# A change to a kernel

A Trainium2 kernel in raw Bass. Each change is traced through the code before it is run; then its result is given, and at the end why.

## The inputs

From the reference program:

~~~python
kernel_name = 'mk_gnn_preln_d4_gnn_r64_3d1b52'
~~~

The reference program's inputs, by name, type and shape:

~~~text
x: float32 [100000, 64]
src: int32 [50000]
dst: int32 [50000]
edge_attr_64: float32 [50000, 64]
L0_gnn_W3: float32 [128, 64]
L0_gnn_b3: float32 [128]
L0_gnn_W4: float32 [64, 128]
L0_gnn_b4: float32 [64]
L1_gnn_W: float32 [64, 64]
L1_gnn_b: float32 [64]
L1_gnn_eps: float32 []
L2_gnn_attn_w: float32 [1, 128]
L2_gnn_temp: float32 [9]
~~~

## The kernel

This version passes the check below. Parts that the changes do not touch are left out, as marked.

~~~python
_N, _E, _D = 100000, 50000, 64
def _build(nc, x, src, dst, edge_attr, W3, b3, W4, b4, W1, b1, eps, attn_w, temp, out):
    import math
    from contextlib import ExitStack
    import concourse.bass as bass
    from concourse import mybir
    f32, f16, i32 = mybir.dt.float32, mybir.dt.float16, mybir.dt.int32
    ALU = mybir.AluOpType
    ACT = mybir.ActivationFunctionType
    AXX = mybir.AxisListType.X
    ds = bass.ds
    P = 128
    N, E, D = _N, _E, _D
    HID = W3.shape[0]
    CH = 14
    NCH = 28
    COLS = CH * NCH
    EP = P * COLS
    assert EP >= E and NCH % 2 == 0
    LASTP = E - (P - 1) * COLS
    assert 0 < LASTP <= COLS
    FC = COLS
    XC = COLS + 2
    AW = D + 3
    REG = EP + 1
    ZERO = EP
    TILE = P * CH
    NT = -(-N // TILE)
    assert NT % 2 == 0
    LOB = 1024
    NHI = -(-N // LOB)
    PAD = 1 << 20
    BIG = 1 << 22
    NEG = -1e38
    LN_EPS = 1e-5
    LEAK = 0.01
# ... lines 37 to 40 left out
    ctx = ExitStack()
    with ctx:
        def sb(name, shape, dt=f32):
            return ctx.enter_context(nc.sbuf_tensor(name, shape, dt))
        def sem(name):
            return ctx.enter_context(nc.semaphore(name))
        def dram(name, shape, dt=f32):
            return nc.dram_tensor(name, shape, dt, kind="Internal").ap()
        tab_a = dram("tab_a", [N + EP, D])
        tab_b = dram("tab_b", [N + EP, D])
        tab_c = dram("tab_c", [N + EP, D])
        tab_d = dram("tab_d", [N + REG, AW])
        tab_e = dram("tab_e", [N + REG, D])
# ... lines 54 to 58 left out
        X = sb("X", [P, XC, D])
# ... lines 60 to 76 left out
        after = sb("after", [P, COLS])
        dinv = sb("dinv", [P, XC])
# ... lines 79 to 91 left out
        F_DST, F_SEAT, F_TAB, F_SEAT_W, F_TAB_W, F_OUT = range(6)
# ... lines 93 to 99 left out
        w3T = sb("w3T", [P, HID])
        w4T = sb("w4T", [HID, D])
        w1T = sb("w1T", [P, D])
        b3c = sb("b3c", [HID, 1])
        b4b = sb("b4b", [P, D])
        b1b = sb("b1b", [P, D])
        eps1 = sb("eps1", [P, 1])
        attn = sb("attn", [P, 2 * D])
        tempb = sb("tempb", [P, K2 + 1])
        mixb = sb("mixb", [P, K3 + 1])
# ... lines 110 to 112 left out
        G = sb("G", [P, 2, CH, AW])
# ... lines 114 to 116 left out
        xin = sb("xin", [P, 2, CH, D])
        own = xin
        SL = 2 * CH * D
# ... lines 120 to 123 left out
        U = shared[0:HID, 0:SL].rearrange("p (h q n) -> p h q n", h=2, q=CH // 2)
        ea = shared[:, SL:2 * SL].rearrange("p (s j f) -> p s j f", s=2, j=CH)
        DT = shared[:, 2 * SL:2 * SL + 2 * P].rearrange("p (a b) -> p a b", a=2)
        ET = shared[:, 2 * SL + 2 * P:2 * SL + 4 * P].rearrange("p (a b) -> p a b", a=2)
        carry = sb("carry", [P, AW])
        agg = sb("agg", [P, CH, D])
# ... lines 130 to 132 left out
        rowsA = sb("rowsA", [P, CH, D])
        rowsB = sb("rowsB", [P, CH, D])
        rowsC = sb("rowsC", [P, CH, D])
        rowsD = sb("rowsD", [P, CH, AW])
        rowsE = sb("rowsE", [P, CH, D])
        hT = sb("hT", [P, CH // 2, P])
# ... lines 139 to 143 left out
        FR = sb("FR", [P, 2, AW])
        fown = sb("fown", [P, 2, D])
        TF = sb("TF", [P, P + 1])
        IT = sb("IT", [P, P])
        MF = sb("MF", [P, P + 1])
# ... lines 149 to 152 left out
        iota16 = half[:, 0:LOB]
        hot_lo = half[:, LOB:3 * LOB].rearrange("p (a b) -> p a b", a=2)
        hot_hi = half[:, 3 * LOB:3 * LOB + 2 * P].rearrange("p (a b) -> p a b", a=2)
        iotaN = lookI[:, :, 3].bitcast(i32)
        placeI = idxC
        TR = ctx.enter_context(nc.psum_tensor("TR", [P, 1024], f32))
        HP = ctx.enter_context(nc.psum_tensor("HP", [P, 4, 512], f32))
        MI = ctx.enter_context(nc.psum_tensor("MI", [P, 512], f32))
        HI = HP[:, 0:2, :]
        iotas = sem("iotas")
        cleared = sem("cleared")
# ... lines 164 to 167 left out
        dve_step = sem("dve_step")
# ... lines 169 to 189 left out
        x_loaded = [sem("x_loaded0"), sem("x_loaded1")]
        out_stored = [sem("out_stored0"), sem("out_stored1")]
        rows_ready = sem("rows_ready")
        stored = {k: sem(f"stored_{k}") for k in "abcde"}
        var_ready = sem("var_ready")
        sd_ready = sem("sd_ready")
        dif_ready = sem("dif_ready")
        exp_ready = sem("exp_ready")
        mixed_ready = sem("mixed_ready")
        rowsT_ready = sem("rowsT_ready")
        rowsT_copied = sem("rowsT_copied")
        hid_ready = sem("hid_ready")
        hid_copied = sem("hid_copied")
        conv_ready = sem("conv_ready")
        to_turn = sem("to_turn")
        turned = sem("turned")
        f_gathered = sem("f_gathered")
        f_ready = sem("f_ready")
        f_stored = sem("f_stored")
        step_done = sem("step_done")
        final_ready = [sem("final_ready0"), sem("final_ready1")]
# ... lines 211 to 213 left out
        class Reached:
            def __init__(self, eng, name):
                self.eng, self.reg = eng, eng.alloc_register(name)
                eng.reg_mov(self.reg, 0)
            def more(self, n):
                self.eng.reg_add(self.reg, self.reg, n)
                return self.reg
            def skip(self, n):
                self.eng.reg_add(self.reg, self.reg, n)
        sp_waited, pool_waited, pe_waited = sem("sp_waited"), sem("pool_waited"), sem("pe_waited")
        def cols(t, c, n=CH):
            return t[:, ds(c * n, n)]
        def seats(table, first, c):
            return table[first:first + EP, :].rearrange("(p j) f -> p j f", p=P)[:, ds(c * CH, CH), :]
        def nodes(table, first):
            return table[ds(first, TILE), :].rearrange("(p j) f -> p j f", p=P)
        def wide(t, n=D):
            return t.unsqueeze(2).to_broadcast([t.shape[0], t.shape[1], n])
        def flat_rows(t, R):
            return t.unsqueeze(1).to_broadcast([P, R, t.shape[1]])
        TILES = [t * TILE for t in range(NT - 1)] + [N - TILE]
        block = ctx.enter_context(nc.Block())
        @block.sync
        def _(sp):
            r_used = [Reached(sp, f"sp_used{s}") for s in (0, 1)]
# ... lines 239 to 246 left out
            for t, v in ((b4b, b4), (b1b, b1), (tempb, temp)):
                sp.dma_start(t[:, :], v.unsqueeze(0).to_broadcast([P, t.shape[1]])).then_inc(loaded, 16)
            sp.dma_start(eps1[:, :], eps.unsqueeze(0).to_broadcast([P, 1])).then_inc(loaded, 16)
            sp.dma_start(attn[:, :], attn_w.to_broadcast([P, 2 * D])).then_inc(loaded, 16)
            sp.wait_ge(cleared, 1)
            B = P - 1
# ... lines 253 to 274 left out
            with sp.Fori(0, NT // 2 - 1) as i:
                for s in (0, 1):
                    sp.wait_ge(out_stored[s], r_out[s].reg)
                    sp.sem_inc(sp_waited, 1)
                    r_out[s].skip(16)
                    sp.dma_start(xin[:, s, :, :], nodes(x, (2 * i + s) * TILE)).then_inc(x_loaded[s], 16)
            for s in (0, 1):
                sp.wait_ge(out_stored[s], r_out[s].reg)
                sp.sem_inc(sp_waited, 1)
                r_out[s].skip(16)
                sp.dma_start(xin[:, s, :, :], nodes(x, TILES[NT - 2 + s])).then_inc(x_loaded[s], 16)
            for s in (0, 1):
                sp.wait_ge(out_stored[s], r_out[s].reg)
                sp.sem_inc(sp_waited, 1)
            r_fs = Reached(sp, "sp_fs")
            r_st = {k: Reached(sp, f"sp_stored_{k}") for k in "abc"}
            for k, t in (("a", tab_a), ("b", tab_b), ("c", tab_c)):
                if k == "c":
                    sp.wait_ge(ea_padded, 32)
                sp.wait_ge(stored[k], r_st[k].more(16 * (NCH + NT)))
                sp.sem_inc(sp_waited, 1)
                sp.wait_ge(f_stored, r_fs.more(16))
                sp.sem_inc(sp_waited, 1)
                with sp.Fori(0, NCH // 2) as i:
                    for s in (0, 1):
                        c = 2 * i + s
                        sp.wait_ge(used[s], r_used[s].reg)
                        sp.sem_inc(sp_waited, 1)
                        r_used[s].skip(1)
# ... lines 304 to 314 left out
        def _(pool):
# ... lines 316 to 328 left out
            def last_row(table):
                pool.reg_add(bound, zero, table.shape[0] - 1)
            def gather(to, table, index, s):
                pool.indirect_dma_start(to, None, table, bass.IndirectOffsetOnAxis(ap=index, axis=0),
                                        bounds_check=bound, oob_is_err=False).then_inc(s, 16)
            def scatter(table, index, frm, s):
                pool.indirect_dma_start(table, bass.IndirectOffsetOnAxis(ap=index, axis=0), frm, None,
                                        bounds_check=bound, oob_is_err=False).then_inc(s, 16)
# ... lines 337 to 407 left out
            def sweep(table, idx, W, done=gathered):
                with pool.Fori(0, NCH // 2) as i:
                    for s in (0, 1):
                        pool.wait_ge(used[s], r_used[s].reg)
                        pool.sem_inc(pool_waited, 1)
                        r_used[s].skip(1)
                        pool.wait_ge(raw_stored[s], r_raw[s].reg)
                        pool.sem_inc(pool_waited, 1)
                        r_raw[s].skip(16)
                        pool.tensor_copy(idxs[:, s, :], cols(idx, 2 * i + s)).then_inc(pool_step, 1)
                        pool.wait_ge(pool_step, r_step.more(1))
                        pool.sem_inc(pool_waited, 1)
                        last_row(table)
                        for j in range(CH):
                            gather(G[:, s, j, 0:W], table, idxs[:, s, j:j + 1], done[s])
            def front_sums(table, col, W):
                for s in (0, 1):
                    pool.wait_ge(raw_stored[s], r_raw[s].reg)
                    pool.sem_inc(pool_waited, 1)
                last_row(table)
                gather(FR[:, 0, 0:W], table, fidx[:, col:col + 1], f_gathered)
            def front_rows(table, col, frm):
                pool.wait_ge(f_ready, r_fr.more(1))
                pool.sem_inc(pool_waited, 1)
                last_row(table)
                scatter(table, fidx[:, col:col + 1], frm, f_stored)
                pool.wait_ge(f_stored, r_fs.more(16))
                pool.sem_inc(pool_waited, 1)
            r_fs.skip(0)
            r_stored = {k: Reached(pool, f"pool_stored_{k}") for k in "abcde"}
            front_rows(tab_a, F_TAB_W, rowsA[:, 0, :])
            pool.wait_ge(stored["a"], r_stored["a"].more(16 * (NCH + NT)))
            pool.sem_inc(pool_waited, 1)
            sweep(tab_a, idxA, D)
            front_sums(raw, F_SEAT, D)
            front_rows(tab_b, F_TAB_W, rowsB[:, 0, :])
            pool.wait_ge(stored["b"], r_stored["b"].more(16 * (NCH + NT)))
            pool.sem_inc(pool_waited, 1)
            sweep(tab_b, idxA, D)
            front_sums(raw, F_SEAT, D)
            front_rows(tab_c, F_TAB_W, rowsC[:, 0, :])
            pool.wait_ge(stored["c"], r_stored["c"].more(16 * (NCH + NT)))
            pool.sem_inc(pool_waited, 1)
            sweep(tab_c, idxA, D)
            front_sums(raw, F_SEAT, D)
            front_rows(tab_d, F_TAB_W, rowsD[:, 0, :])
            pool.wait_ge(stored["d"], r_stored["d"].more(16 * (NCH + NT)))
            pool.sem_inc(pool_waited, 1)
            pool.wait_ge(zeros_stored, 64)
            pool.wait_ge(step_done, r_sd.more(1))
# ... lines 458 to 465 left out
                front_sums(tab_d, F_TAB, AW)
                front_rows(tab_d, F_TAB_W, FR[:, 0, :])
            front_rows(tab_e, F_TAB_W, rowsE[:, 0, :])
            pool.wait_ge(stored["e"], r_stored["e"].more(16 * (NCH + NT)))
            pool.sem_inc(pool_waited, 1)
            pool.wait_ge(step_done, r_sd.more(1))
            pool.sem_inc(pool_waited, 1)
# ... lines 473 to 481 left out
            for s in (0, 1):
                pool.wait_ge(out_stored[s], 16 * NT // 2)
            r_fin = [Reached(pool, f"pool_fin{s}") for s in (0, 1)]
            last_row(out)
            with pool.Fori(0, NCH // 2) as i:
                for s in (0, 1):
                    pool.wait_ge(final_ready[s], r_fin[s].more(1))
                    pool.sem_inc(pool_waited, 1)
                    pool.wait_ge(scattered[s], r_sc[s].reg)
                    pool.sem_inc(pool_waited, 1)
                    r_sc[s].skip(16 * CH)
# ... lines 493 to 499 left out
            for s in (0, 1):
                pool.wait_ge(scattered[s], r_sc[s].reg)
                pool.sem_inc(pool_waited, 1)
            pool.wait_ge(final_stored, 16)
            pool.wait_ge(look_stored, 16)
        @block.scalar
        def _(act):
# ... lines 507 to 512 left out
            def root(R):
                act.wait_ge(var_ready, r_var.more(1))
                nc.scalar.activation(lnw[:, 4, 0:R], lnw[:, 3, 0:R], ACT.Sqrt, bias=lneps[:, 0:1],
                                     scale=1.0 / D).then_inc(sd_ready, 1)
            def turn_copy(R):
                act.wait_ge(rowsT_ready, r_rt.more(1))
                q = R // 2
                for a, b in ((0, min(q, 4)), (4, q)):
                    if b > a:
                        last = nc.scalar.activation(hT[:, a:b, :].rearrange("p a b -> p (a b)"),
                                                    TR[:, a * P:b * P], ACT.Copy)
                last.then_inc(rowsT_copied, 1)
            def hidden(R):
                turn_copy(R)
                act.wait_ge(hid_ready, r_hid.more(1))
                q = R // 2
                for h in (0, 1):
                    for g, (a, b) in enumerate(((0, min(q, 4)), (4, q))):
                        if b > a:
                            last = nc.scalar.activation(U[:, h, a:b, :].rearrange("p a b -> p (a b)"),
                                                        HP[:, 2 * h + g, 0:(b - a) * P], ACT.Relu,
                                                        bias=b3c[:, 0:1])
                last.then_inc(hid_copied, 1)
            def store_rows(to, frm, s):
                act.wait_ge(rows_ready, r_rows.more(1))
                act.dma_start(to, frm).then_inc(s, 16)
            def store_raw(to, s, W):
                act.wait_ge(raw_ready, r_raw.more(1))
                act.dma_start(to, G[:, s, :, 0:W]).then_inc(raw_stored[s], 16)
            def exps():
                act.wait_ge(dif_ready, r_dif.more(1))
                nc.scalar.activation(expd[:, :], dif[:, :], ACT.Exp).then_inc(exp_ready, 1)
# ... lines 545 to 552 left out
                root(CH)
                store_rows(seats(tab_a, N, c), rowsA[:, :, :], stored["a"])
            root(2)
            def dense(s, first):
                root(CH)
                store_rows(nodes(tab_a, first), rowsA[:, :, :], stored["a"])
                hidden(CH)
                store_rows(nodes(tab_b, first), rowsB[:, :, :], stored["b"])
                root(CH)
                store_rows(nodes(tab_c, first), rowsC[:, :, :], stored["c"])
                turn_copy(CH)
                root(CH)
                store_rows(nodes(tab_d, first), rowsD[:, :, :], stored["d"])
                root(CH)
                store_rows(nodes(tab_e, first), rowsE[:, :, :], stored["e"])
                store_rows(nodes(out, first), xin[:, s, :, :], out_stored[s])
            with act.Fori(0, NT // 2 - 1) as i:
                for s in (0, 1):
                    dense(s, (2 * i + s) * TILE)
            dense(0, TILES[NT - 2])
            act.wait_ge(out_stored[0], 16 * NT // 2)
            dense(1, TILES[NT - 1])
            with act.Fori(0, NCH // 2) as i:
                for s in (0, 1):
                    store_raw(seats(raw, 0, 2 * i + s), s, D)
# ... lines 578 to 614 left out
        def _(pe):
# ... lines 616 to 619 left out
            r_turn = Reached(pe, "pe_turn")
            r_hot = Reached(pe, "pe_hot")
            r_hu = Reached(pe, "pe_hu")
            def turn(rows, R):
                for q in range(R // 2):
                    last = nc.tensor.transpose(TR[:, q * P:(q + 1) * P],
                                               rows[:, 2 * q:2 * q + 2, :].rearrange("p a b -> p (a b)"),
                                               ident[:, :])
                last.then_inc(rowsT_ready, 1)
                pe.wait_ge(rowsT_copied, r_rt.more(1))
                pe.sem_inc(pe_waited, 1)
            def hidden(rows, R):
                turn(rows, R)
                q = R // 2
                for h in (0, 1):
                    for g, (a, b) in enumerate(((0, min(q, 4)), (4, q))):
                        if b > a:
                            last = nc.tensor.matmul(HP[:, 2 * h + g, 0:(b - a) * P],
                                                    w3T[h * D:(h + 1) * D, :],
                                                    hT[h * D:(h + 1) * D, a:b, :].rearrange("p a b -> p (a b)"),
                                                    start=True, stop=True)
                last.then_inc(hid_ready, 1)
                pe.wait_ge(hid_copied, r_hid.more(1))
                pe.sem_inc(pe_waited, 1)
                for r in range(R):
                    last = nc.tensor.matmul(TR[:, r * D:(r + 1) * D], U[:, r % 2, r // 2, :], w4T[:, :],
                                            start=True, stop=True)
                last.then_inc(conv_ready, 1)
            def linear(rows, R):
                turn(rows, R)
                for r in range(R):
                    h = r % 2
                    at = h * 512 + r // 2 * D
                    last = nc.tensor.matmul(TR[:, at:at + D], hT[h * D:(h + 1) * D, r // 2, :],
                                            w1T[h * D:(h + 1) * D, :], start=True, stop=True)
                last.then_inc(conv_ready, 1)
            def turn_one(to, frm, n):
                pe.wait_ge(to_turn, r_turn.more(1))
                pe.sem_inc(pe_waited, 1)
                nc.tensor.transpose(to, frm, ident[0:n, 0:n]).then_inc(turned, 1)
            pe.wait_ge(iotas, 1)
            pe.wait_ge(loaded, 16 * 20)
# ... lines 662 to 670 left out
            with pe.Fori(0, NCH):
                pe.wait_ge(hist_used, r_hu.reg)
                pe.sem_inc(pe_waited, 1)
                r_hu.skip(1)
                for j in range(CH):
                    pe.wait_ge(hot_ready, r_hot.more(1))
                    pe.sem_inc(pe_waited, 1)
                    for h in (0, 1):
                        last = nc.tensor.matmul(HI[0:NHI, h, :], hot_hi[:, j % 2, 0:NHI],
                                                hot_lo[:, j % 2, h * 512:(h + 1) * 512],
                                                start=(j == 0), stop=(j == CH - 1))
                    last.then_inc(hot_used, 1)
            pe.wait_ge(wcopied, 1)
            r_rows.skip(NCH)
            with pe.Fori(0, NT):
                pe.wait_ge(rows_ready, r_rows.more(1))
                pe.sem_inc(pe_waited, 1)
                hidden(rowsA, CH)
                r_rows.skip(5)
                pe.wait_ge(mixed_ready, r_mix.more(1))
                pe.sem_inc(pe_waited, 1)
                linear(agg, CH)
            def carry_turns(W):
                turn_one(MI[0:W, 0:P], carry[:, 0:W], P)
                turn_one(MI[:, 128:128 + W], IT[0:W, :], W)
            with pe.Fori(0, NCH):
                pe.wait_ge(mixed_ready, r_mix.more(1))
                pe.sem_inc(pe_waited, 1)
                hidden(agg, CH)
            carry_turns(D)
            pe.wait_ge(mixed_ready, r_mix.more(1))
            pe.sem_inc(pe_waited, 1)
            hidden(agg, 2)
            carry_turns(D)
            with pe.Fori(0, NCH):
                pe.wait_ge(mixed_ready, r_mix.more(1))
                pe.sem_inc(pe_waited, 1)
                linear(agg, CH)
            carry_turns(D)
            pe.wait_ge(mixed_ready, r_mix.more(1))
            pe.sem_inc(pe_waited, 1)
            linear(agg, 2)
            def spread_turns():
                turn_one(MI[0:1, 0:P], fm[:, 0:1], P)
                turn_one(MI[:, 128:129], row[:, 1, 0:P], 1)
# ... lines 716 to 725 left out
        def _(dve):
# ... lines 727 to 741 left out
            def nth():
                steps[0] += 1
                return steps[0]
            def fresh():
                dve.sem_clear(dve_step)
                steps[0] = 0
# ... lines 748 to 794 left out
            def at_front(to, arr):
                v.tensor_tensor(tmpA[:, :], front[:, :], arr, ALU.mult).then_inc(dve_step, 1)
                dve.wait_ge(dve_step, nth())
                v.tensor_reduce(to, tmpA[:, :], AXX, ALU.add).then_inc(dve_step, 1)
                dve.wait_ge(dve_step, nth())
# ... lines 800 to 826 left out
            dve.wait_ge(weightsT, 1)
            v.tensor_copy(w3T[:, :], TR[:, 0:P])
            v.tensor_copy(w4T[:, :], TR[:, P:P + D])
            v.tensor_copy(w1T[:, :], TR[:, 2 * P:2 * P + D]).then_inc(dve_step, 1)
            dve.wait_ge(dve_step, nth())
            dve.sem_inc(wcopied, 1)
            def to_pe():
                dve.sem_inc(to_turn, 1)
                dve.wait_ge(turned, r_turned.more(1))
# ... lines 836 to 841 left out
            to_pe()
            v.tensor_copy(allcT[:, :], MI[:, 0:P]).then_inc(dve_step, 1)
            dve.wait_ge(dve_step, nth())
            to_pe()
            v.tensor_copy(noendT[:, :], MI[0:1, 0:P]).then_inc(dve_step, 1)
            dve.wait_ge(dve_step, nth())
            v.memset(row[:, :, :], 0.0)
# ... lines 849 to 854 left out
            to_pe()
            v.tensor_tensor_scan(row[:, 0, 1:P + 1], allcT[0:1, :], MI[0:1, 0:P], 0.0, ALU.mult, ALU.add).then_inc(dve_step, 1)
            dve.wait_ge(dve_step, nth())
            v.tensor_tensor(row[:, 1, 0:P], row[:, 0, 0:P], c0T[0:1, :], ALU.mult).then_inc(dve_step, 1)
            dve.wait_ge(dve_step, nth())
            to_pe()
            v.tensor_copy(fm[:, 1:2], MI[:, 128:129]).then_inc(dve_step, 1)
            dve.wait_ge(dve_step, nth())
            v.scalar_tensor_tensor(tmpA[:, :], front[:, :], fm[:, 1:2], tmpA[:, :], ALU.mult, ALU.add).then_inc(dve_step, 1)
# ... lines 864 to 915 left out
            def norm(xr, to, R):
                m_sum, m_dif, m2, var, sd, rs = (lnw[:, k, 0:R] for k in range(6))
                for r in range(R):
                    last = v.bn_stats(st[:, r, :], xr[:, r, :])
                last.then_inc(dve_step, 1)
                dve.wait_ge(dve_step, nth())
                v.tensor_tensor(m_sum, st[:, 0:R, 1], st[:, 0:R, 4], ALU.add)
                v.tensor_tensor(m2, st[:, 0:R, 2], st[:, 0:R, 5], ALU.add)
                v.tensor_tensor(m_dif, st[:, 0:R, 1], st[:, 0:R, 4], ALU.subtract).then_inc(dve_step, 1)
                dve.wait_ge(dve_step, nth())
                v.tensor_tensor(m_dif, m_dif, m_dif, ALU.mult).then_inc(dve_step, 1)
                dve.wait_ge(dve_step, nth())
                v.scalar_tensor_tensor(var, m_dif, D / 4.0, m2, ALU.mult, ALU.add).then_inc(dve_step, 1)
                dve.wait_ge(dve_step, nth())
                dve.sem_inc(var_ready, 1)
                v.scalar_tensor_tensor(xm[:, 0:R, :], wide(m_sum), -0.5, xr, ALU.mult, ALU.add)
                dve.wait_ge(sd_ready, r_sd.more(1))
                v.reciprocal(rs, sd).then_inc(dve_step, 1)
                dve.wait_ge(dve_step, nth())
                v.scalar_tensor_tensor(to, xm[:, 0:R, :], 0.0, wide(rs), ALU.max, ALU.mult).then_inc(dve_step, 1)
                dve.wait_ge(dve_step, nth())
            def xcols(c):
                return X[:, ds(c * CH, CH), :]
            def attention_row(to, xr, R):
                for k in (0, 1):
                    v.tensor_tensor(xm[:, 0:R, :], to[:, :, 0:D], flat_rows(attn[:, k * D:(k + 1) * D], R),
                                    ALU.mult).then_inc(dve_step, 1)
                    dve.wait_ge(dve_step, nth())
                    v.tensor_reduce(to[:, :, D + k:D + k + 1], xm[:, 0:R, :], AXX, ALU.add).then_inc(dve_step, 1)
                    dve.wait_ge(dve_step, nth())
                v.scalar_tensor_tensor(xr, to[:, :, 0:D], tempb[:, 0:1], xr, ALU.mult, ALU.add).then_inc(dve_step, 1)
                dve.wait_ge(dve_step, nth())
            def stage_a(xr, dv, R, ready):
                norm(xr, rowsA[:, 0:R, :], R)
                v.tensor_tensor(rowsA[:, 0:R, :], rowsA[:, 0:R, :], wide(dv), ALU.mult).then_inc(dve_step, 1)
                dve.wait_ge(dve_step, nth())
                dve.sem_inc(ready, 1)
# ... lines 953 to 956 left out
            with dve.Fori(0, NCH) as c:
                fresh()
                v.tensor_copy(chn[:, 0, :], dinv[:, ds(c * CH, CH)]).then_inc(dve_step, 1)
                dve.wait_ge(dve_step, nth())
                dve.wait_ge(stored["a"], r_stored["a"].reg)
                r_stored["a"].skip(16)
                stage_a(xcols(c), chn[:, 0, :], CH, rows_ready)
            dve.wait_ge(stored["a"], r_stored["a"].reg)
            stage_a(X[:, FC:XC, :], dinv[:, FC:XC], 2, f_ready)
            dve.wait_ge(f_stored, r_fs.more(16))
            v.tensor_copy(fown[:, :, :], rowsA[:, 0:2, :]).then_inc(dve_step, 1)
            dve.wait_ge(dve_step, nth())
            def dense(s):
                xs = xin[:, s, :, :]
                conv = TR[:, 0:CH * D].rearrange("p (a b) -> p a b", b=D)
                dve.wait_ge(x_loaded[s], r_xl[s].more(16))
                dve.wait_ge(stored["a"], r_stored["a"].reg)
                r_stored["a"].skip(16)
                norm(xs, rowsA[:, :, :], CH)
                dve.sem_inc(rows_ready, 1)
                dve.wait_ge(stored["b"], r_stored["b"].reg)
                r_stored["b"].skip(16)
                dve.wait_ge(conv_ready, r_conv.more(1))
                v.tensor_copy(rowsB[:, :, :], conv)
                v.tensor_tensor(agg[:, :, :], conv, flat_rows(b4b[:, :], CH), ALU.add).then_inc(dve_step, 1)
                dve.wait_ge(dve_step, nth())
                dve.sem_inc(rows_ready, 1)
                v.tensor_tensor(xs, xs, agg[:, :, :], ALU.add).then_inc(dve_step, 1)
                dve.wait_ge(dve_step, nth())
                dve.wait_ge(stored["c"], r_stored["c"].reg)
                r_stored["c"].skip(16)
                norm(xs, rowsC[:, :, :], CH)
                dve.sem_inc(rows_ready, 1)
                v.tensor_scalar(agg[:, :, :], rowsC[:, :, :], eps1[:, 0:1], None, ALU.mult).then_inc(dve_step, 1)
                dve.wait_ge(dve_step, nth())
                dve.sem_inc(mixed_ready, 1)
                stage_d(xs, CH, rows_ready)
                dve.wait_ge(stored["e"], r_stored["e"].reg)
                r_stored["e"].skip(16)
                stage_e(xs, CH, rows_ready)
                dve.sem_inc(rows_ready, 1)
            def stage_d(xr, R, ready):
                q = R // 2
                conv = TR[:, :].rearrange("p (h q f) -> p q h f", h=2, f=D)[:, 0:q, :, :]
                bias = b1b[:, :].unsqueeze(1).unsqueeze(1).to_broadcast([P, q, 2, D])
                dve.wait_ge(conv_ready, r_conv.more(1))
                v.tensor_tensor(agg[:, 0:R, :].rearrange("p (q h) f -> p q h f", h=2), conv, bias,
                                ALU.add).then_inc(dve_step, 1)
                dve.wait_ge(dve_step, nth())
                v.scalar_tensor_tensor(xr, agg[:, 0:R, :], 0.0, xr, ALU.max, ALU.add).then_inc(dve_step, 1)
                dve.wait_ge(dve_step, nth())
                dve.wait_ge(stored["d"], r_stored["d"].reg)
                if ready is rows_ready:
                    r_stored["d"].skip(16)
                norm(xr, rowsD[:, 0:R, 0:D], R)
                attention_row(rowsD[:, 0:R, :], xr, R)
                dve.sem_inc(ready, 1)
            def stage_e(xr, R, ready):
                norm(xr, rowsE[:, 0:R, :], R)
                v.scalar_tensor_tensor(xr, rowsE[:, 0:R, :], mixb[:, 0:1], xr, ALU.mult, ALU.add).then_inc(dve_step, 1)
                dve.wait_ge(dve_step, nth())
                dve.sem_inc(ready, 1)
            with dve.Fori(0, NT // 2):
                fresh()
                for s in (0, 1):
                    dense(s)
            dve.wait_ge(look_done, 1)
            v.tensor_scalar(tmpA[:, :], idxA[:, :], float(N), None, ALU.is_ge).then_inc(dve_step, 1)
            dve.wait_ge(dve_step, nth())
# ... lines 1026 to 1033 left out
            def begin():
                v.memset(carry[:, :], 0.0).then_inc(dve_step, 1)
                dve.wait_ge(dve_step, nth())
            def chain(s, W, go):
                for j in range(CH):
                    before = carry[:, 0:W] if j == 0 else G[:, s, j - 1, 0:W]
                    v.scalar_tensor_tensor(G[:, s, j, 0:W], before, go[:, j:j + 1], G[:, s, j, 0:W],
                                           ALU.mult, ALU.add).then_inc(dve_step, 1)
                    dve.wait_ge(dve_step, nth())
                dve.sem_inc(raw_ready, 1)
                v.tensor_copy(carry[:, 0:W], G[:, s, CH - 1, 0:W]).then_inc(dve_step, 1)
                dve.wait_ge(dve_step, nth())
            def carry_in(W):
                to_pe()
                v.memset(TF[0:W, 0:1], 0.0)
                v.tensor_tensor_scan(TF[0:W, 1:P + 1], allcT[0:W, :], MI[0:W, 0:P], 0.0,
                                     ALU.mult, ALU.add).then_inc(dve_step, 1)
                dve.wait_ge(dve_step, nth())
                v.tensor_tensor(IT[0:W, :], TF[0:W, 0:P], c0T[0:W, :], ALU.mult).then_inc(dve_step, 1)
                dve.wait_ge(dve_step, nth())
                to_pe()
                dve.wait_ge(f_gathered, r_fg.more(16))
                v.tensor_tensor(FR[:, 0, 0:W], FR[:, 0, 0:W], MI[:, 128:128 + W], ALU.add).then_inc(dve_step, 1)
                dve.wait_ge(dve_step, nth())
            def stage_b(m, o, dv, R, ready, s=None):
# ... lines 1059 to 1179 left out
            def seats_only():
                v.tensor_scalar(idxC[:, :], seatf[:, :], float(N), None, ALU.add).then_inc(dve_step, 1)
                dve.wait_ge(dve_step, nth())
                dve.sem_inc(step_done, 1)
# ... lines 1184 to 1374 left out
_ARGS = ["x", "src", "dst", "edge_attr_64", "L0_gnn_W3", "L0_gnn_b3", "L0_gnn_W4", "L0_gnn_b4",
         "L1_gnn_W", "L1_gnn_b", "L1_gnn_eps", "L2_gnn_attn_w", "L2_gnn_temp"]
def kernel(**inputs):
# ... lines 1378 to 1383 left out
    for name in _ARGS:
# ... lines 1385 to 1388 left out
        args.append(nc.dram_tensor(f"in_{name}", a.shape, mybir.dt.from_np(a.dtype), kind="ExternalInput").ap())
    out = nc.dram_tensor("out", [_N, _D], mybir.dt.float32, kind="ExternalOutput").ap()
# ... lines 1391 to 1394 left out
~~~

## The check

Each version is built for the chip and then run in the instruction-level simulator with its race detector on. The run must end, and the outputs must be finite and agree with the reference within bounds. A version can fail by a data race, a semaphore race, a deadlock, NaN or inf, wrong values, a read of memory that it has not written, or a refusal by the build. The simulator fills memory that was never written with NaN and refuses most reads of bytes that still belong to an earlier tile.

## Change 1, to the kernel above

~~~diff
--- before.py
+++ after.py
@@ -100,6 +100,7 @@
         w3T = sb("w3T", [P, HID])
         w4T = sb("w4T", [HID, D])
         w1T = sb("w1T", [P, D])
+        w1Te = sb("w1Te", [P, D])
         b3c = sb("b3c", [HID, 1])
         b4b = sb("b4b", [P, D])
         b1b = sb("b1b", [P, D])
@@ -153,11 +154,15 @@
         iota16 = half[:, 0:LOB]
         hot_lo = half[:, LOB:3 * LOB].rearrange("p (a b) -> p a b", a=2)
         hot_hi = half[:, 3 * LOB:3 * LOB + 2 * P].rearrange("p (a b) -> p a b", a=2)
+        row_ac = [rowsA, rowsC]
+        row_be = [rowsB, rowsE]
+        row_d = [rowsD, G[:, 0, :, :]]
         iotaN = lookI[:, :, 3].bitcast(i32)
         placeI = idxC
         TR = ctx.enter_context(nc.psum_tensor("TR", [P, 1024], f32))
         HP = ctx.enter_context(nc.psum_tensor("HP", [P, 4, 512], f32))
-        MI = ctx.enter_context(nc.psum_tensor("MI", [P, 512], f32))
+        TR1 = ctx.enter_context(nc.psum_tensor("TR1", [P, 1024], f32))
+        MI = HP[:, 3, :]
         HI = HP[:, 0:2, :]
         iotas = sem("iotas")
         cleared = sem("cleared")
@@ -191,6 +196,7 @@
         out_stored = [sem("out_stored0"), sem("out_stored1")]
         rows_ready = sem("rows_ready")
         stored = {k: sem(f"stored_{k}") for k in "abcde"}
+        dense_stored = {k: [sem(f"dense_{k}0"), sem(f"dense_{k}1")] for k in "abcde"}
         var_ready = sem("var_ready")
         sd_ready = sem("sd_ready")
         dif_ready = sem("dif_ready")
@@ -201,9 +207,11 @@
         hid_ready = sem("hid_ready")
         hid_copied = sem("hid_copied")
         conv_ready = sem("conv_ready")
+        conv_copied = sem("conv_copied")
         to_turn = sem("to_turn")
         turned = sem("turned")
         f_gathered = sem("f_gathered")
+        f_rows = sem("f_rows")
         f_ready = sem("f_ready")
         f_stored = sem("f_stored")
         step_done = sem("step_done")
@@ -232,6 +240,7 @@
         def flat_rows(t, R):
             return t.unsqueeze(1).to_broadcast([P, R, t.shape[1]])
         TILES = [t * TILE for t in range(NT - 1)] + [N - TILE]
+        TR_OF = [TR, TR1]
         block = ctx.enter_context(nc.Block())
         @block.sync
         def _(sp):
@@ -291,7 +300,7 @@
             for k, t in (("a", tab_a), ("b", tab_b), ("c", tab_c)):
                 if k == "c":
                     sp.wait_ge(ea_padded, 32)
-                sp.wait_ge(stored[k], r_st[k].more(16 * (NCH + NT)))
+                sp.wait_ge(stored[k], r_st[k].more(16 * NCH))
                 sp.sem_inc(sp_waited, 1)
                 sp.wait_ge(f_stored, r_fs.more(16))
                 sp.sem_inc(sp_waited, 1)
@@ -435,23 +444,37 @@
                 pool.sem_inc(pool_waited, 1)
             r_fs.skip(0)
             r_stored = {k: Reached(pool, f"pool_stored_{k}") for k in "abcde"}
-            front_rows(tab_a, F_TAB_W, rowsA[:, 0, :])
-            pool.wait_ge(stored["a"], r_stored["a"].more(16 * (NCH + NT)))
+            front_rows(tab_a, F_TAB_W, fown[:, 0, :])
+            pool.wait_ge(stored["a"], r_stored["a"].more(16 * NCH))
+            pool.sem_inc(pool_waited, 1)
+            pool.wait_ge(dense_stored["a"][0], 16 * NT // 2)
+            pool.wait_ge(dense_stored["a"][1], 16 * NT // 2)
+            pool.sem_inc(pool_waited, 1)
+            pool.wait_ge(dense_stored["d"][1], 16 * NT // 2)
             pool.sem_inc(pool_waited, 1)
             sweep(tab_a, idxA, D)
             front_sums(raw, F_SEAT, D)
             front_rows(tab_b, F_TAB_W, rowsB[:, 0, :])
-            pool.wait_ge(stored["b"], r_stored["b"].more(16 * (NCH + NT)))
+            pool.wait_ge(stored["b"], r_stored["b"].more(16 * NCH))
+            pool.sem_inc(pool_waited, 1)
+            pool.wait_ge(dense_stored["b"][0], 16 * NT // 2)
+            pool.wait_ge(dense_stored["b"][1], 16 * NT // 2)
             pool.sem_inc(pool_waited, 1)
             sweep(tab_b, idxA, D)
             front_sums(raw, F_SEAT, D)
             front_rows(tab_c, F_TAB_W, rowsC[:, 0, :])
-            pool.wait_ge(stored["c"], r_stored["c"].more(16 * (NCH + NT)))
+            pool.wait_ge(stored["c"], r_stored["c"].more(16 * NCH))
+            pool.sem_inc(pool_waited, 1)
+            pool.wait_ge(dense_stored["c"][0], 16 * NT // 2)
+            pool.wait_ge(dense_stored["c"][1], 16 * NT // 2)
             pool.sem_inc(pool_waited, 1)
             sweep(tab_c, idxA, D)
             front_sums(raw, F_SEAT, D)
             front_rows(tab_d, F_TAB_W, rowsD[:, 0, :])
-            pool.wait_ge(stored["d"], r_stored["d"].more(16 * (NCH + NT)))
+            pool.wait_ge(stored["d"], r_stored["d"].more(16 * NCH))
+            pool.sem_inc(pool_waited, 1)
+            pool.wait_ge(dense_stored["d"][0], 16 * NT // 2)
+            pool.wait_ge(dense_stored["d"][1], 16 * NT // 2)
             pool.sem_inc(pool_waited, 1)
             pool.wait_ge(zeros_stored, 64)
             pool.wait_ge(step_done, r_sd.more(1))
@@ -466,7 +489,10 @@
                 front_sums(tab_d, F_TAB, AW)
                 front_rows(tab_d, F_TAB_W, FR[:, 0, :])
             front_rows(tab_e, F_TAB_W, rowsE[:, 0, :])
-            pool.wait_ge(stored["e"], r_stored["e"].more(16 * (NCH + NT)))
+            pool.wait_ge(stored["e"], r_stored["e"].more(16 * NCH))
+            pool.sem_inc(pool_waited, 1)
+            pool.wait_ge(dense_stored["e"][0], 16 * NT // 2)
+            pool.wait_ge(dense_stored["e"][1], 16 * NT // 2)
             pool.sem_inc(pool_waited, 1)
             pool.wait_ge(step_done, r_sd.more(1))
             pool.sem_inc(pool_waited, 1)
@@ -514,16 +540,15 @@
                 act.wait_ge(var_ready, r_var.more(1))
                 nc.scalar.activation(lnw[:, 4, 0:R], lnw[:, 3, 0:R], ACT.Sqrt, bias=lneps[:, 0:1],
                                      scale=1.0 / D).then_inc(sd_ready, 1)
-            def turn_copy(R):
+            def turn_copy(R, T=TR):
                 act.wait_ge(rowsT_ready, r_rt.more(1))
                 q = R // 2
                 for a, b in ((0, min(q, 4)), (4, q)):
                     if b > a:
                         last = nc.scalar.activation(hT[:, a:b, :].rearrange("p a b -> p (a b)"),
-                                                    TR[:, a * P:b * P], ACT.Copy)
+                                                    T[:, a * P:b * P], ACT.Copy)
                 last.then_inc(rowsT_copied, 1)
-            def hidden(R):
-                turn_copy(R)
+            def hidden_relu(R):
                 act.wait_ge(hid_ready, r_hid.more(1))
                 q = R // 2
                 for h in (0, 1):
@@ -533,6 +558,9 @@
                                                         HP[:, 2 * h + g, 0:(b - a) * P], ACT.Relu,
                                                         bias=b3c[:, 0:1])
                 last.then_inc(hid_copied, 1)
+            def hidden(R):
+                turn_copy(R)
+                hidden_relu(R)
             def store_rows(to, frm, s):
                 act.wait_ge(rows_ready, r_rows.more(1))
                 act.dma_start(to, frm).then_inc(s, 16)
@@ -553,25 +581,64 @@
                 root(CH)
                 store_rows(seats(tab_a, N, c), rowsA[:, :, :], stored["a"])
             root(2)
-            def dense(s, first):
+            r_be = [Reached(act, f"act_be{s}") for s in (0, 1)]
+            r_conv = Reached(act, "act_conv")
+            r_cc = Reached(act, "act_cc")
+            def conv_rows(s):
+                act.wait_ge(dense_stored["e"][s], r_be[s].reg)
+                r_be[s].skip(16)
+                act.wait_ge(conv_ready, r_conv.more(1))
+                nc.scalar.activation(row_be[s][:, :, :].rearrange("p a b -> p (a b)"),
+                                     TR_OF[s][:, 0:CH * D], ACT.Copy).then_inc(conv_copied, 1)
+                act.wait_ge(conv_copied, r_cc.more(1))
+            def dense_a(s, first):
                 root(CH)
-                store_rows(nodes(tab_a, first), rowsA[:, :, :], stored["a"])
-                hidden(CH)
-                store_rows(nodes(tab_b, first), rowsB[:, :, :], stored["b"])
+                store_rows(nodes(tab_a, first), row_ac[s][:, :, :], dense_stored["a"][s])
+                turn_copy(CH, TR_OF[s])
+            def dense_c(s, first):
                 root(CH)
-                store_rows(nodes(tab_c, first), rowsC[:, :, :], stored["c"])
-                turn_copy(CH)
+                store_rows(nodes(tab_c, first), row_ac[s][:, :, :], dense_stored["c"][s])
+                turn_copy(CH, TR_OF[s])
+                r_conv.skip(1)
+            def dense_de(s, first, o, first_o):
                 root(CH)
-                store_rows(nodes(tab_d, first), rowsD[:, :, :], stored["d"])
+                if o is not None:
+                    hidden_relu(CH)
+                store_rows(nodes(tab_d, first), row_d[s][:, :, :], dense_stored["d"][s])
                 root(CH)
-                store_rows(nodes(tab_e, first), rowsE[:, :, :], stored["e"])
-                store_rows(nodes(out, first), xin[:, s, :, :], out_stored[s])
-            with act.Fori(0, NT // 2 - 1) as i:
-                for s in (0, 1):
-                    dense(s, (2 * i + s) * TILE)
-            dense(0, TILES[NT - 2])
+                if o is not None:
+                    conv_rows(o)
+                    act.dma_start(nodes(tab_b, first_o), row_be[o][:, :, :]).then_inc(dense_stored["b"][o], 16)
+                store_rows(nodes(tab_e, first), row_be[s][:, :, :], dense_stored["e"][s])
+                act.dma_start(nodes(out, first), xin[:, s, :, :]).then_inc(out_stored[s], 16)
+            dense_a(0, TILES[0])
+            hidden_relu(CH)
+            conv_rows(0)
+            act.dma_start(nodes(tab_b, TILES[0]), row_be[0][:, :, :]).then_inc(dense_stored["b"][0], 16)
+            dense_c(0, TILES[0])
+            dense_a(1, TILES[1])
+            dense_de(0, TILES[0], 1, TILES[1])
+            dense_c(1, TILES[1])
+            with act.Fori(1, NT // 2 - 1) as i:
+                dense_a(0, 2 * i * TILE)
+                dense_de(1, (2 * i - 1) * TILE, 0, 2 * i * TILE)
+                dense_c(0, 2 * i * TILE)
+                dense_a(1, (2 * i + 1) * TILE)
+                dense_de(0, 2 * i * TILE, 1, (2 * i + 1) * TILE)
+                dense_c(1, (2 * i + 1) * TILE)
+            dense_a(0, TILES[NT - 2])
+            dense_de(1, TILES[NT - 3], 0, TILES[NT - 2])
+            dense_c(0, TILES[NT - 2])
+            act.wait_ge(dense_stored["a"][0], 16 * NT // 2)
+            act.wait_ge(dense_stored["b"][0], 16 * NT // 2)
+            dense_a(1, TILES[NT - 1])
+            dense_de(0, TILES[NT - 2], 1, TILES[NT - 1])
+            act.wait_ge(dense_stored["c"][0], 16 * NT // 2)
+            dense_c(1, TILES[NT - 1])
+            act.wait_ge(dense_stored["d"][0], 16 * NT // 2)
+            act.wait_ge(dense_stored["e"][0], 16 * NT // 2)
             act.wait_ge(out_stored[0], 16 * NT // 2)
-            dense(1, TILES[NT - 1])
+            dense_de(1, TILES[NT - 1], None, None)
             with act.Fori(0, NCH // 2) as i:
                 for s in (0, 1):
                     store_raw(seats(raw, 0, 2 * i + s), s, D)
@@ -620,16 +687,16 @@
             r_turn = Reached(pe, "pe_turn")
             r_hot = Reached(pe, "pe_hot")
             r_hu = Reached(pe, "pe_hu")
-            def turn(rows, R):
+            def turn(rows, R, T=TR):
                 for q in range(R // 2):
-                    last = nc.tensor.transpose(TR[:, q * P:(q + 1) * P],
+                    last = nc.tensor.transpose(T[:, q * P:(q + 1) * P],
                                                rows[:, 2 * q:2 * q + 2, :].rearrange("p a b -> p (a b)"),
                                                ident[:, :])
                 last.then_inc(rowsT_ready, 1)
                 pe.wait_ge(rowsT_copied, r_rt.more(1))
                 pe.sem_inc(pe_waited, 1)
-            def hidden(rows, R):
-                turn(rows, R)
+            def hidden(rows, R, T=TR):
+                turn(rows, R, T)
                 q = R // 2
                 for h in (0, 1):
                     for g, (a, b) in enumerate(((0, min(q, 4)), (4, q))):
@@ -642,16 +709,16 @@
                 pe.wait_ge(hid_copied, r_hid.more(1))
                 pe.sem_inc(pe_waited, 1)
                 for r in range(R):
-                    last = nc.tensor.matmul(TR[:, r * D:(r + 1) * D], U[:, r % 2, r // 2, :], w4T[:, :],
+                    last = nc.tensor.matmul(T[:, r * D:(r + 1) * D], U[:, r % 2, r // 2, :], w4T[:, :],
                                             start=True, stop=True)
                 last.then_inc(conv_ready, 1)
-            def linear(rows, R):
-                turn(rows, R)
+            def linear(rows, R, T=TR, w=w1T):
+                turn(rows, R, T)
                 for r in range(R):
                     h = r % 2
                     at = h * 512 + r // 2 * D
-                    last = nc.tensor.matmul(TR[:, at:at + D], hT[h * D:(h + 1) * D, r // 2, :],
-                                            w1T[h * D:(h + 1) * D, :], start=True, stop=True)
+                    last = nc.tensor.matmul(T[:, at:at + D], hT[h * D:(h + 1) * D, r // 2, :],
+                                            w[h * D:(h + 1) * D, :], start=True, stop=True)
                 last.then_inc(conv_ready, 1)
             def turn_one(to, frm, n):
                 pe.wait_ge(to_turn, r_turn.more(1))
@@ -682,14 +749,29 @@
                     last.then_inc(hot_used, 1)
             pe.wait_ge(wcopied, 1)
             r_rows.skip(NCH)
-            with pe.Fori(0, NT):
+            r_cc = Reached(pe, "pe_cc")
+            def dense_products(s):
                 pe.wait_ge(rows_ready, r_rows.more(1))
                 pe.sem_inc(pe_waited, 1)
-                hidden(rowsA, CH)
-                r_rows.skip(5)
-                pe.wait_ge(mixed_ready, r_mix.more(1))
+                hidden(row_ac[s], CH, TR_OF[s])
+            def dense_linear(s):
+                pe.wait_ge(rows_ready, r_rows.more(1))
                 pe.sem_inc(pe_waited, 1)
-                linear(agg, CH)
+                pe.wait_ge(conv_copied, r_cc.more(1))
+                pe.sem_inc(pe_waited, 1)
+                linear(row_ac[s], CH, TR_OF[s], w1Te)
+            dense_products(0)
+            dense_linear(0)
+            dense_products(1)
+            r_rows.skip(2)
+            dense_linear(1)
+            with pe.Fori(0, NT // 2 - 1):
+                dense_products(0)
+                r_rows.skip(2)
+                dense_linear(0)
+                dense_products(1)
+                r_rows.skip(2)
+                dense_linear(1)
             def carry_turns(W):
                 turn_one(MI[0:W, 0:P], carry[:, 0:W], P)
                 turn_one(MI[:, 128:128 + W], IT[0:W, :], W)
@@ -827,7 +909,8 @@
             dve.wait_ge(weightsT, 1)
             v.tensor_copy(w3T[:, :], TR[:, 0:P])
             v.tensor_copy(w4T[:, :], TR[:, P:P + D])
-            v.tensor_copy(w1T[:, :], TR[:, 2 * P:2 * P + D]).then_inc(dve_step, 1)
+            v.tensor_copy(w1T[:, :], TR[:, 2 * P:2 * P + D])
+            v.tensor_scalar(w1Te[:, :], TR[:, 2 * P:2 * P + D], eps1[:, 0:1], None, ALU.mult).then_inc(dve_step, 1)
             dve.wait_ge(dve_step, nth())
             dve.sem_inc(wcopied, 1)
             def to_pe():
@@ -962,42 +1045,43 @@
                 r_stored["a"].skip(16)
                 stage_a(xcols(c), chn[:, 0, :], CH, rows_ready)
             dve.wait_ge(stored["a"], r_stored["a"].reg)
-            stage_a(X[:, FC:XC, :], dinv[:, FC:XC], 2, f_ready)
-            dve.wait_ge(f_stored, r_fs.more(16))
+            stage_a(X[:, FC:XC, :], dinv[:, FC:XC], 2, f_rows)
             v.tensor_copy(fown[:, :, :], rowsA[:, 0:2, :]).then_inc(dve_step, 1)
             dve.wait_ge(dve_step, nth())
-            def dense(s):
+            dve.sem_inc(f_ready, 1)
+            def dense_a(s):
+                dve.wait_ge(x_loaded[s], r_xl[s].more(16))
+                dve.wait_ge(dense_stored["c"][s], r_dc[s].reg)
+                r_dc[s].skip(16)
+                norm(xin[:, s, :, :], row_ac[s][:, :, :], CH)
+                dve.sem_inc(rows_ready, 1)
+            def dense_c(s):
                 xs = xin[:, s, :, :]
-                conv = TR[:, 0:CH * D].rearrange("p (a b) -> p a b", b=D)
-                dve.wait_ge(x_loaded[s], r_xl[s].more(16))
-                dve.wait_ge(stored["a"], r_stored["a"].reg)
-                r_stored["a"].skip(16)
-                norm(xs, rowsA[:, :, :], CH)
+                conv = TR_OF[s][:, 0:CH * D].rearrange("p (a b) -> p a b", b=D)
+                dve.wait_ge(conv_ready, r_conv.more(1))
+                v.tensor_tensor(agg[:, :, :], conv, flat_rows(b4b[:, :], CH), ALU.add).then_inc(dve_step, 1)
+                dve.wait_ge(dve_step, nth())
+                v.tensor_tensor(xs, xs, agg[:, :, :], ALU.add).then_inc(dve_step, 1)
+                dve.wait_ge(dve_step, nth())
+                dve.wait_ge(dense_stored["a"][s], r_da[s].more(16))
+                norm(xs, row_ac[s][:, :, :], CH)
                 dve.sem_inc(rows_ready, 1)
-                dve.wait_ge(stored["b"], r_stored["b"].reg)
-                r_stored["b"].skip(16)
-                dve.wait_ge(conv_ready, r_conv.more(1))
-                v.tensor_copy(rowsB[:, :, :], conv)
-                v.tensor_tensor(agg[:, :, :], conv, flat_rows(b4b[:, :], CH), ALU.add).then_inc(dve_step, 1)
-                dve.wait_ge(dve_step, nth())
+            def dense_de(s):
+                xs = xin[:, s, :, :]
+                after_linear(xs, CH, TR_OF[s])
+                dve.wait_ge(dense_stored["d"][s], r_dd[s].reg)
+                r_dd[s].skip(16)
+                norm(xs, row_d[s][:, :, 0:D], CH)
+                attention_row(row_d[s][:, :, :], xs, CH)
                 dve.sem_inc(rows_ready, 1)
-                v.tensor_tensor(xs, xs, agg[:, :, :], ALU.add).then_inc(dve_step, 1)
-                dve.wait_ge(dve_step, nth())
-                dve.wait_ge(stored["c"], r_stored["c"].reg)
-                r_stored["c"].skip(16)
-                norm(xs, rowsC[:, :, :], CH)
+                dve.wait_ge(dense_stored["b"][s], r_db[s].more(16))
+                norm(xs, row_be[s][:, :, :], CH)
+                v.scalar_tensor_tensor(xs, row_be[s][:, :, :], mixb[:, 0:1], xs, ALU.mult, ALU.add).then_inc(dve_step, 1)
+                dve.wait_ge(dve_step, nth())
                 dve.sem_inc(rows_ready, 1)
-                v.tensor_scalar(agg[:, :, :], rowsC[:, :, :], eps1[:, 0:1], None, ALU.mult).then_inc(dve_step, 1)
-                dve.wait_ge(dve_step, nth())
-                dve.sem_inc(mixed_ready, 1)
-                stage_d(xs, CH, rows_ready)
-                dve.wait_ge(stored["e"], r_stored["e"].reg)
-                r_stored["e"].skip(16)
-                stage_e(xs, CH, rows_ready)
-                dve.sem_inc(rows_ready, 1)
-            def stage_d(xr, R, ready):
+            def after_linear(xr, R, T=TR):
                 q = R // 2
-                conv = TR[:, :].rearrange("p (h q f) -> p q h f", h=2, f=D)[:, 0:q, :, :]
+                conv = T[:, :].rearrange("p (h q f) -> p q h f", h=2, f=D)[:, 0:q, :, :]
                 bias = b1b[:, :].unsqueeze(1).unsqueeze(1).to_broadcast([P, q, 2, D])
                 dve.wait_ge(conv_ready, r_conv.more(1))
                 v.tensor_tensor(agg[:, 0:R, :].rearrange("p (q h) f -> p q h f", h=2), conv, bias,
@@ -1005,6 +1089,8 @@
                 dve.wait_ge(dve_step, nth())
                 v.scalar_tensor_tensor(xr, agg[:, 0:R, :], 0.0, xr, ALU.max, ALU.add).then_inc(dve_step, 1)
                 dve.wait_ge(dve_step, nth())
+            def stage_d(xr, R, ready):
+                after_linear(xr, R)
                 dve.wait_ge(stored["d"], r_stored["d"].reg)
                 if ready is rows_ready:
                     r_stored["d"].skip(16)
@@ -1016,10 +1102,24 @@
                 v.scalar_tensor_tensor(xr, rowsE[:, 0:R, :], mixb[:, 0:1], xr, ALU.mult, ALU.add).then_inc(dve_step, 1)
                 dve.wait_ge(dve_step, nth())
                 dve.sem_inc(ready, 1)
-            with dve.Fori(0, NT // 2):
+            r_da, r_db, r_dc, r_dd = ([Reached(dve, f"dve_dense_{k}{s}") for s in (0, 1)] for k in "abcd")
+            v.memset(row_d[1][:, :, AW - 1:AW], 1.0).then_inc(dve_step, 1)
+            dve.wait_ge(dve_step, nth())
+            dense_a(0)
+            dense_c(0)
+            dense_a(1)
+            dense_de(0)
+            dense_c(1)
+            with dve.Fori(0, NT // 2 - 1):
                 fresh()
-                for s in (0, 1):
-                    dense(s)
+                dense_a(0)
+                dense_de(1)
+                dense_c(0)
+                dense_a(1)
+                dense_de(0)
+                dense_c(1)
+            dense_de(1)
+            dve.wait_ge(f_stored, r_fs.more(16))
             dve.wait_ge(look_done, 1)
             v.tensor_scalar(tmpA[:, :], idxA[:, :], float(N), None, ALU.is_ge).then_inc(dve_step, 1)
             dve.wait_ge(dve_step, nth())
~~~

### Trace

1. Hunks, in order.
 - `w1Te` is a new SBUF tensor [P, 64] f32, 256 B per partition.
 - `row_ac`, `row_be` and `row_d` name row buffers by slot; `row_d[1]` is `G[:, 0, :, :]`.
 - `TR1` takes two PSUM banks and `MI` becomes `HP[:, 3, :]`.
 - New semaphores are `dense_stored[k][s]`, `conv_copied` and `f_rows`.
 - SP and Pool waits drop from NCH + NT to NCH stores, and Pool gains `dense_stored` waits.
 - ScalarE splits `hidden` into `turn_copy` and `hidden_relu`, adds `conv_rows` and interleaves two tiles.
 - TensorE gets `T` and `w` arguments and a new order.
 - VectorE builds `w1Te`, copies `fown` earlier, and splits `dense` into `dense_a`, `dense_c` and `dense_de`.

2. PSUM space. `TR` [P, 1024] f32 is 4096 B, or 2 banks; `HP` is 4 banks; `TR1` is 2. The total is 8 of 8, and `MI` costs nothing more. SBUF growth is 256 B; the total cannot be formed from the printed lines.

3. Does `MI` in HP bank 3 meet `hidden`? With R = 14, q = 7, so h = 1, g = 1 writes 384 columns of bank 3. ScalarE's Relu reads them before `pe.wait_ge(hid_copied, ...)` passes, and `carry_turns` comes later on TensorE. VectorE's reads of `MI` are closed by `dve.wait_ge(dve_step, nth())` before its next signal. `hidden(agg, 2)` has q = 1 and touches banks 0 and 2 only. `HI` uses banks 0 and 1. Closed by those waits.

4. Counts on `rows_ready`, relative to the loop's start. VectorE increments a0 = 1, c0 = 2, a1 = 3, d0 = 4, e0 = 5, c1 = 6; then a0 = 7, d1 = 8, e1 = 9, c0 = 10, a1 = 11, and so on. TensorE waits for 1, 2, 3, skips 2, waits 6; in the loop 7, skips 2, 10, 11, skips 2, 14. These agree. ScalarE waits once per `store_rows`, four per tile, in the same order; the out store rides on e's increment, which follows the update of `xs`.

5. Counts on `conv_ready`. TensorE gives products0 = 1, linear0 = 2, products1 = 3, linear1 = 4, then 5 to 8 in the first loop trip. VectorE waits c0 = 1, de0 = 2, c1 = 3, de1 = 4, c0 = 5. ScalarE waits 1, skips to 2, waits 3, skips to 4, waits 5. They agree to the last `dense_de(1)`, and no wait cycle appears: `root` calls on ScalarE come in the order of VectorE's `norm` calls.

6. Last tiles. N = 100000, TILE = 1792, NT = 56. Tile 54 covers 96768 to 98559 and tile 55 starts at 98208, so 352 rows overlap. ScalarE waits a[0] and b[0] at 448 before `dense_a(1, TILES[NT - 1])`, c[0] before `dense_c`, and d[0], e[0], out[0] before `dense_de`. Each overlapping DRAM write is therefore ordered.

7. Reuse of row buffers. c's norm into `row_ac[s]` follows `dense_stored["a"][s]`, and also conv_ready, which follows the TensorE transposes of those rows. The next a waits for `dense_stored["c"][s]`, and comes after `dense_de(s)` has seen the linear result. `row_be[s]` is refilled by ScalarE after e[s] and by VectorE after b[s]. `xin[s]` is reloaded by SP after `out_stored[s]`. Pool's gathers into `G` slot 0 wait for `dense_stored["d"][1]`, and the memset of its last column precedes the first store of `row_d[1]`. Earlier users of `G` may lie in lines left out.

8. `TR` overwritten too soon? `dense_linear` waits c's `rows_ready`, which follows VectorE's read, and `conv_copied`, which follows ScalarE's read. The next `dense_products(0)` follows a0, issued after `dense_de(0)`. TensorE writes are ordered against both readers.

9. Are the two readers ordered against each other? The removed code had VectorE do both `v.tensor_copy(rowsB[:, :, :], conv)` and the bias add, on one engine. Now ScalarE runs `act.wait_ge(conv_ready, r_conv.more(1))` and reads `TR_OF[s][:, 0:CH * D]`, while VectorE runs `dve.wait_ge(conv_ready, r_conv.more(1))` and adds `conv` with the bias from the same tensor. Trip one: s = 0, both wait for 1, and both read columns 0 to 895 of `TR`, which is the whole of its first bank and 384 columns of its second, on all 128 partitions.

10. Could anything delay one reader behind the other there? ScalarE's other wait is `dense_stored["e"][0]` at register 0, met at once. VectorE does not wait for `conv_copied`; only TensorE does, in `dense_linear`. ScalarE does not wait for VectorE between `conv_ready` and its activation. So one increment releases both, and the 896-element reads begin together. For tile 1, ScalarE's read may slide behind a `root`, yet still no edge orders the pair; the same holds in each loop trip.

11. Is a read beside a read harmless? The Trainium skill's PSUM page states that any two of TensorE, ScalarE and VectorE on one bank and quadrant at once raise `PSUM_COLLISION`, reads against reads included, and that colliding readers mostly get wrong data. It adds that hardware does not arbitrate. This is a bank conflict, and no line closes it. Whether the simulator's detector counts two reads is the uncertain part.

12. Remaining places. `w1Te` scales the weights by `eps1`, and (eps1·C)·W equals C·(eps1·W); where `eps1` gains its final value lies in lines left out. `fown` is copied before `f_ready`, and Pool's first `front_rows` now reads `fown[:, 0, :]`; `f_stored` is awaited after the dense loop. The row buffers' last stores before `stage_b` and `stage_c` depend on unseen waits; `rowsB`, `rowsA` and `rowsD` are covered by ScalarE's waits of step 6.

13. Weighing. Semaphore arithmetic, tile overlap and buffer reuse close on printed lines. The first open fault is the ScalarE and VectorE pair on the banks of `TR`, released by one `conv_ready` increment at the first tile. The forecast is a data race of the PSUM bank kind, with doubt left for a detector that passes read against read.

Verdict before the run: it fails with a data race (chance of passing: 40 in 100).

### Result

The version failed with a data race.

~~~text
PsumBankConflict: PSUM bank conflict (core 0): Activation READ(TR) and the earlier DVE READ(TR) both use PSUM bank 0, partitions 0-31, and nothing orders them: the earlier instruction is DVE instruction #1668 and engine Activation is only synchronized with DVE instructions through #1667.
Prior Instruction I-3206 : DVE TensorTensor wait:S[conv_ready]>=R[DVE_dve_conv] out=[dt.float32@agg_set:[[896, 128], [1, 896]]] in=[dt.float32@TR_set:[[1024, 128], [1, 896]], dt.float32@b4b_set:[[64, 128], [0, 14], [1, 64]]] op=AluOpType.add  update:S[dve_step]++1
Current Instruction I-1443 : ACT Activation wait:S[conv_ready]>=R[Activation_act_conv] out=[dt.float32@rowsB_set:[[896, 128], [1, 896]]] in=[dt.float32@TR_set:[[1024, 128], [1, 896]], 0, 1, 0] func=ActivationFunctionType.Copy  update:S[conv_copied]++1
~~~

## Trying a fix

Steps 9 to 11 found it. DVE #1668, the add in `dense_c`, and the Copy in `conv_rows` read `TR` bank 0; both wait on `conv_ready` only, and Activation knows DVE through #1667. The add must wait for `conv_copied`; both slots use `dense_c`.

~~~diff
--- before.py
+++ after.py
@@ -1059,4 +1059,5 @@
                 xs = xin[:, s, :, :]
                 conv = TR_OF[s][:, 0:CH * D].rearrange("p (a b) -> p a b", b=D)
+                dve.wait_ge(conv_copied, r_cvc.more(1))
                 dve.wait_ge(conv_ready, r_conv.more(1))
                 v.tensor_tensor(agg[:, :, :], conv, flat_rows(b4b[:, :], CH), ALU.add).then_inc(dve_step, 1)
@@ -1104,4 +1105,5 @@
                 dve.sem_inc(ready, 1)
             r_da, r_db, r_dc, r_dd = ([Reached(dve, f"dve_dense_{k}{s}") for s in (0, 1)] for k in "abcd")
+            r_cvc = Reached(dve, "dve_conv_copied")
             v.memset(row_d[1][:, :, AW - 1:AW], 1.0).then_inc(dve_step, 1)
             dve.wait_ge(dve_step, nth())
~~~

One `conv_copied` increment per tile meets one `dense_c`, in the same slot order, so VectorE reads after ScalarE. No cycle arises: `conv_rows` needs `conv_ready` and an older e store, and the `root` calls before it serve norms that VectorE runs before `dense_c`. ScalarE waits for each own increment, which orders the next. One more VectorE register is taken. Left-out uses of `eps1` and `G` remain the main doubt. Chance of passing: 77 in 100.

The patched version passed the check.

The run confirms the cure on the simulator only; it was not run on a chip. The bias add now follows ScalarE's copy, giving up their overlap; the interleaving stays. Since c's `rows_ready` now follows that wait too, TensorE's `conv_copied` wait in `dense_linear` is redundant. "both wait on `conv_ready` only" is false: `conv_rows` also waits for `dense_stored["e"][s]`. The doubts about `eps1` and `G` rest on left-out lines.

## Why change 1 failed

The deciding rule is in the Trainium skill's PSUM page: two engines on one bank and quadrant must be kept apart, reads against reads included. A shared wait on the producer's increment orders each reader after the producer, not one reader after the other.

The old `dense` had VectorE make both reads, and the rule is about two engines.

A run on a chip could go wrong too: that page reports `PSUM_COLLISION` and mostly wrong data for overlapping ScalarE and VectorE reads. This kernel was not run on a chip.

The trace in hindsight. The forecast was right. Steps 9 and 10 decided it, and step 11 supplied the rule. The doubt left there, "Whether the simulator's detector counts two reads", is settled: it does.

Step 10 is false in a detail. It says of the wait for `conv_copied` that "only TensorE does, in `dense_linear`"; ScalarE waits for it too, with `act.wait_ge(conv_copied, r_cc.more(1))` after its activation in `conv_rows`. That wait orders nothing against VectorE's read, so the step's conclusion stands.

Steps 7 and 12 leave the earlier users of `G`, the value of `eps1` and the waits of `stage_b` and `stage_c` to left-out lines. Step 13's "tile overlap and buffer reuse close on printed lines" is therefore too strong for buffer reuse. The patched version passed, so the check found no second fault there.

To carry over. When a change puts two accesses to one PSUM bank and quadrant on different engines, check that something orders them against each other; a shared wait on the producer's semaphore does not, and read against read counts as a conflict, at disjoint columns too.
